# A change to a kernel

A Trainium2 kernel in raw Bass. Each change is traced through the code before it is run; then its result is given, and at the end why.

## The inputs

From the reference program:

~~~python
kernel_name = 'mk_conv_preact_d1_conv_nchw128_r2_94fca1'
~~~

The reference program's inputs, by name, type and shape:

~~~text
x: float32 [4, 64, 128, 128]
L0_conv_w_qkv: float32 [192, 64]
L0_conv_b_qkv: float32 [192]
L0_conv_w_dw: float32 [192, 1, 3, 3]
L0_conv_b_dw: float32 [192]
L0_conv_temperature: float32 [4, 1, 1]
L0_conv_w_mlp: float32 [64, 64]
L0_conv_b_mlp: float32 [64]
L0_conv_w_proj: float32 [64, 64]
L0_conv_b_proj: float32 [64]
~~~

## The kernel

This version passes the check below. Parts that the changes do not touch are left out, as marked.

~~~python
from contextlib import ExitStack
import numpy as np
import concourse.bass as bass
from concourse import mybir
ALU = mybir.AluOpType
ACT = mybir.ActivationFunctionType
F32 = mybir.dt.float32
AX_X = mybir.AxisListType.X
B, C, H, W = 4, 64, 128, 128
HEADS, WS = 4, 8
HW = WS * WS
QKV = 3 * C
P = 2 * C
PAIRS = B // 2
TAPS = 9
EPS = 1e-5
BAND = 2 * WS
BANDS = H // BAND
CHUNKS = PAIRS * BANDS
COLS = W // WS
HALF = C // 2
NW = 4 * COLS
BATCH = 4
BATCHES = COLS // BATCH
STEPS = CHUNKS * BATCHES
PATCH = WS + 2
NPATCH = PATCH * PATCH
EDGES = 9
K = NPATCH + EDGES
FIXED = NPATCH + 3
TOP = FIXED + 3
PIECE = 12
PIECES = QKV // PIECE
WIDE = 2 * BATCH
STAT_ROWS = 512 // W
STATS = H // STAT_ROWS
SPLIT = 16
GATES = 4
BLOCK = P // 4
LOOKS = (2, 2, 1, 1)
NEG = -3.0e38
TAP_ROWS = 32
PX = 2
TILES = P // TAP_ROWS
BUILDS = HW // (PX * TILES)
def band_of(n):
    return n if n < BANDS else CHUNKS - 1 - n
def rows_used(n):
    return TOP if band_of(n) == 0 else K if band_of(n) == BANDS - 1 else FIXED
def units():
    order = [("mean", 0), ("var", 0)]
    order += [("dw", 0, v) for v in range(3 * HALF // SPLIT)]
    for i in range(STEPS):
        fill = fillers(i)
        order += fill[:ahead(i)] + [("gate", j) for j in gates_in(i) if in_unit(j)] + fill[ahead(i):]
    return {name: at for at, name in enumerate(order)}
def fillers(i):
    n, a = i // BATCHES + 1, i % BATCHES
    if n == CHUNKS:
        return []
    if a < 2:
        fill = [("mix", n, g) for g in range(8 * a, 8 * a + 8)]
    else:
        fill = [("dw", n, v) for v in range(3 * (a - 2), 3 * (a - 2) + 3)]
    if (n, a) == (BANDS - 1, 0):
        fill += [("mean", 1)]
    if (n, a) == (BANDS - 1, 1):
        fill += [("var", 1)]
    return fill
def ahead(i):
    return 2 if i % BATCHES < 2 else 1
def gates_in(i):
    n, a = i // BATCHES + 1, i % BATCHES
    if a < 2:
        return (i + 2,)
    return (i + 1, i + 2) if a == 3 and n < CHUNKS else ()
def in_unit(j):
    return j > 1 and j % BATCHES == 1
def beside_scores(j):
    return j + 1 - max(j - 1, 0) // BATCHES
def gelus_in(i):
    a = i % BATCHES
    return (i, i + 1) if a == 2 else gates_in(i) if a == 3 else ()
def looks_until(i):
    return min(i // BATCHES * sum(LOOKS) + sum(LOOKS[:i % BATCHES]), STATS)
def build(nc, x, taps, hot, edges, weights, out):
    with ExitStack() as ctx:
        def sb(name, shape, dt=F32):
            return ctx.enter_context(nc.sbuf_tensor(name, shape, dt))
        def psum(name, shape):
            return ctx.enter_context(nc.psum_tensor(name, shape, F32))
        def sem(name):
            return ctx.enter_context(nc.semaphore(name))
# ... lines 94 to 97 left out
        T = sb("T", [P, BAND + 2, W + 2])
# ... lines 99 to 101 left out
        probs_t = sb("probs_t", [P, WIDE, C])
        v_t = sb("v_t", [P, BATCH * P])
# ... lines 104 to 115 left out
        at = [sum(sizes[:n]) for n in range(len(sizes) + 1)]
        ident, group_mean, mlp, proj_row, w1, other_head, b_mlp, b_proj = (
            consts[:, at[n]:at[n + 1]] for n in range(len(sizes)))
# ... lines 119 to 124 left out
        rest_ps = psum("rest_ps", [P, 4, 512])
        banks = [unit_ps, rest_ps]
        work = [unit_ps[:, 0:2], unit_ps[:, 2:4]]
        quarter = [half[:, 2 * m:2 * m + 2] for half in banks for m in range(2)]
        pair_ps = rest_ps[:, 0:2]
        turn_ps, proj_ps = pair_ps[:, :, 0:2 * P], pair_ps[:, :, 2 * P:]
        score_ps = rest_ps[:, 2:4]
# ... lines 132 to 145 left out
        full = [sem("full0"), sem("full1")]
        free = [sem("free0"), sem("free1")]
        first_full = [sem(f"first_full{m}") for m in range(4)]
        first_free = [sem(f"first_free{m}") for m in range(4)]
        half_ready = sem("half_ready")
        chain = sem("chain")
        built = sem("built")
        dw_ready = sem("dw_ready")
        first_copied = sem("first_copied")
        aggregated = sem("aggregated")
        centred = sem("centred")
        deviated = sem("deviated")
        seen_done = sem("seen_done")
        patches_ready = sem("patches_ready")
        gate_done = sem("gate_done")
        scores_done = sem("scores_done")
        v_t_done = sem("v_t_done")
        mix_done = sem("mix_done")
        proj_done = sem("proj_done")
        masked = sem("masked")
        max_ready = sem("max_ready")
        shifted = sem("shifted")
# ... lines 168 to 172 left out
        v_t_ready = sem("v_t_ready")
        gate_biased = sem("gate_biased")
        gate_ready = sem("gate_ready")
        table_loaded = sem("table_loaded")
        mixed_ready = sem("mixed_ready")
        by_row_in = [sem("by_row_in0"), sem("by_row_in1")]
        out_ready = sem("out_ready")
        number = units()
        halves = x.rearrange("(j b) c h w -> j (b c) h w", j=PAIRS)
        bands = out.rearrange("(j b) c h w -> j (b c) h w", j=PAIRS)
        def wait_full(engine, unit):
            engine.wait_ge(full[number[unit] % 2], number[unit] // 2 + 1)
        def wait_free(engine, unit):
            engine.wait_ge(free[number[unit] % 2], number[unit] // 2 + 1)
        def buffer(unit):
            return number[unit] % 2
        def projected(i):
            return proj_ps if i < STEPS - BATCHES else work[i % 2][:, :, 0:BATCH * HW]
        def band_rows(n):
            top = band_of(n) * BAND - 1
            return max(top, 0), min(top + BAND + 2, H), max(-top, 0)
        def evacuate_first(engine, copy, g):
            engine.wait_ge(first_full[g % 4], g // 4 + 1)
            copy(z[0:NPATCH, :, 4 * g:4 * g + 4].rearrange("p c (b t) -> p c b t", t=2),
                 quarter[g % 4][0:NPATCH, :, 0:2 * QKV].rearrange("p t (b c) -> p c b t", b=2)
                 ).then_inc(first_free[g % 4], 1)
        def evacuate_mix(engine, copy, n, g):
            unit = ("mix", n, g)
            wait_full(engine, unit)
            copy(z[0:NPATCH, :, 4 * g:4 * g + 4].rearrange("p c (b t) -> p c b t", t=2),
                 work[buffer(unit)][0:NPATCH, :, 0:2 * QKV].rearrange("p t (b c) -> p c b t", b=2)
                 ).then_inc(free[buffer(unit)], 1)
        def evacuate_dw(engine, copy, n, v):
            unit = ("dw", n, v)
            if n > 1:
                engine.wait_ge(v_t_done, (n - 1) * BATCHES)
            wait_full(engine, unit)
            kind, at = kind_of(v)
            copy(qkv[:, n % 2, kind, :, at:at + SPLIT],
                 work[buffer(unit)][:].rearrange("p a (c w) -> p w (a c)", w=NW)
                 ).then_inc(free[buffer(unit)], 1)
        def kind_of(v):
            return (2, 0, 1)[v // (HALF // SPLIT)], v % (HALF // SPLIT) * SPLIT
        block = ctx.enter_context(nc.Block())
        @block.sync
        def _(sp):
            def load_t(n):
                sp.wait_ge(patches_ready, n)
                lo, hi, to = band_rows(n)
                sp.dma_start(T[:, to:to + hi - lo, 1:1 + W], halves[n // BANDS, :, lo:hi, :]).then_inc(t_in, 16)
            def prefill(n):
                if n < 2:
                    sp.wait_ge(seen_done, 2 * BANDS)
                else:
                    sp.wait_ge(stored[n % 2], (n // 2) * 16)
                rows = slice(band_of(n) * BAND, (band_of(n) + 1) * BAND)
                sp.dma_start(staged[:, n % 2], halves[n // BANDS, :, rows, :]).then_inc(staged_in[n % 2], 16)
            def load_seen(i):
                for p in range(looks_until(i), looks_until(i + 1)):
                    if p >= 2:
                        sp.wait_ge(seen_done, 2 * BANDS + p - 1)
                    rows = slice(p * STAT_ROWS, (p + 1) * STAT_ROWS)
                    sp.dma_start(seen[:, p % 2], halves[1, :, rows, :]).then_inc(seen_in[p % 2], 16)
            def top_rows(which, p):
                wait_full(sp, ("dw", which * BANDS, 5))
                piece = slice(p * PIECE * NW, (p + 1) * PIECE * NW)
                sp.dma_start(z[FIXED:TOP].rearrange("p c w -> p (c w)")[:, piece],
                             edges[EDGES + 3 * which:EDGES + 3 * which + 3, piece]).then_inc(edges_in, 16)
            def to_rows(j):
                sp.wait_ge(mixed_ready, j + 1)
                if j > 1:
                    sp.wait_ge(proj_done, j - 1)
                for b in range(2):
                    for h in range(2):
                        for t in range(2):
                            here, there = 2 * (h ^ b) + t, 2 * b + h
                            sp.dma_start(by_row[there * BLOCK:(there + 1) * BLOCK, j % 2, t],
                                         gate[here * BLOCK:(here + 1) * BLOCK, j % GATES, b].rearrange(
                                             "p g y -> p (g y)")).then_inc(by_row_in[j % 2], 16)
            def store(n):
                sp.wait_ge(out_ready, (n + 1) * BATCHES)
                rows = slice(band_of(n) * BAND, (band_of(n) + 1) * BAND)
                sp.dma_start(bands[n // BANDS, :, rows, :], staged[:, n % 2]).then_inc(stored[n % 2], 16)
            for n in range(BANDS - 1):
                sp.dma_start(first[n], halves[0, :, n * BAND:(n + 1) * BAND, :]).then_inc(x_in[n], 16)
            sp.dma_start(first[-1][:, 0:BAND // 2], halves[0, :, H - BAND:H - BAND // 2, :]).then_inc(x_in[-1], 16)
            sp.dma_start(first[-1][:, BAND // 2:], halves[0, :, H - BAND // 2:, :]).then_inc(x_last, 16)
            sp.wait_ge(x_last, 16)
            sp.dma_start(z[NPATCH:K].rearrange("p c w -> p (c w)"), edges[0:EDGES]).then_inc(edges_in, 16)
            prefill(0)
            prefill(1)
            load_t(1)
            load_seen(0)
            for i in range(STEPS):
                n, a = i // BATCHES, i % BATCHES
                if i:
                    to_rows(i - 1)
                if a == 0 and n + 2 < CHUNKS:
                    load_t(n + 2)
                if a == 2 and n:
                    store(n - 1)
                if a == 3 and n and n + 1 < CHUNKS:
                    prefill(n + 1)
                load_seen(i + 1)
                if i == STEPS - BATCHES:
                    sp.wait_ge(seen_done, 2 * BANDS + STATS)
                    sp.dma_start(proj, weights[:, sum(sizes):]).then_inc(proj_in, 16)
                if a == 3 and 0 < n % BANDS < 5:
                    for p in range(4):
                        top_rows(n // BANDS, 4 * (n % BANDS - 1) + p)
            last = CHUNKS - 1
            for a in range(BATCHES):
                sp.wait_ge(out_ready, last * BATCHES + a + 1)
                columns = slice(a * BATCH * WS, (a + 1) * BATCH * WS)
                sp.dma_start(bands[PAIRS - 1, :, 0:BAND, columns],
                             staged[:, last % 2, :, columns]).then_inc(stored[last % 2], 16)
            sp.wait_ge(stored[0], 16 * (CHUNKS // 2))
            sp.wait_ge(stored[1], 16 * (CHUNKS // 2 - 1 + BATCHES))
        @block.gpsimd
        def _(pool):
            nc.gpsimd.memset(zeros[:], 0.0).then_inc(zeroed, 1)
        @block.scalar
        def _(act):
            act.dma_start(tap_w, taps).then_inc(taps_in, 16)
            act.dma_start(hot_b, hot).then_inc(hot_in, 16)
            act.dma_start(consts[:], weights[:, 0:sum(sizes)]).then_inc(consts_in, 16)
            def copy(to, of):
                return nc.scalar.activation(to, of, ACT.Copy)
            def evacuate_build(m):
                act.wait_ge(built, m + 1)
                px = PX * TILES
                copy(dw[0:K, :, m * px:(m + 1) * px].rearrange("p c (r x) -> p c r x", x=PX),
                     banks[m % 2][0:K, :, 0:PX * QKV].rearrange("p r (x c) -> p c r x", x=PX)).then_inc(dw_ready, 1)
            def deviation(pair):
                wait_free(act, ("var", pair))
                nc.scalar.activation(small[:, 3:4], small[:, 2:3], ACT.Sqrt).then_inc(deviated, 1)
            def exponent(i):
                act.wait_ge(shifted, i + 1)
                nc.scalar.activation(scores[:], scores[:], ACT.Exp).then_inc(exp_ready, 1)
            def v_up(i):
                act.wait_ge(v_t_done, i + 1)
                if i:
                    act.wait_ge(mix_done, i)
                nc.scalar.activation(v_t[:].rearrange("p (h y) -> p h y", h=2), turn_ps, ACT.Copy).then_inc(v_t_ready, 1)
            def gelu(j):
                if in_unit(j):
                    wait_free(act, ("gate", j))
                else:
                    act.wait_ge(gate_biased, beside_scores(j))
                nc.scalar.activation(gate[:, j % GATES], gate[:, j % GATES], ACT.Gelu).then_inc(gate_ready, 1)
            def exp_table(k):
                if k:
                    act.wait_ge(table_loaded, k)
                nc.scalar.activation(small[:, 7:8], zeros[:, 0:1], ACT.Exp).then_inc(table_loaded, 1)
            for m in range(BUILDS):
                evacuate_build(m)
            act.wait_ge(zeroed, 1)
            nc.scalar.activation(small[:, 6:7], zeros[:, 0:1], ACT.Sqrt)
            act.wait_ge(x_in[0], 16)
            act.wait_ge(x_in[1], 16)
            copy(T[:, 1:, 1:1 + W], loaded[:, 0:BAND + 1]).then_inc(first_copied, 1)
            deviation(0)
            for g in range(0, COLS, 2):
                evacuate_first(act, copy, g)
            evacuate_dw(act, copy, 0, 0)
            evacuate_dw(act, copy, 0, 2)
            gelu(0)
            gelu(1)
            exp_table(0)
            evacuate_dw(act, copy, 0, 4)
            tables = 1
            for i in range(STEPS):
                n, a = i // BATCHES + 1, i % BATCHES
                more = n < CHUNKS
                if a < 2:
                    early = 1 if i and a == 0 else 2
                    if i == 0 or not more:
                        v_up(i)
                    if more:
                        for g in range(early):
                            evacuate_mix(act, copy, n, 8 * a + g)
                    exponent(i)
                    if more:
                        if i and a == 0:
                            evacuate_mix(act, copy, n, 1)
                            evacuate_mix(act, copy, n, 2)
                        if i:
                            v_up(i)
                        for g in range(3 if i and a == 0 else 2, 6):
                            evacuate_mix(act, copy, n, 8 * a + g)
                if a >= 2:
                    if not more:
                        v_up(i)
                    exponent(i)
                    if more:
                        evacuate_dw(act, copy, n, 3 * a - 6)
                        v_up(i)
                if (n, a) == (BANDS - 1, 2):
                    deviation(1)
                now = gelus_in(i)
                for j in now:
                    gelu(j)
                    if more and a == 3 and j == now[0]:
                        evacuate_dw(act, copy, n, 4)
                if more and a == 3:
                    evacuate_dw(act, copy, n, 5)
                if now:
                    exp_table(tables)
                    tables += 1
# ... lines 382 to 387 left out
        def _(dve):
            links = [0]
            def copy(to, of):
                return nc.vector.tensor_copy(to, of)
            def link(ins):
                links[0] += 1
                ins.then_inc(chain, 1)
                dve.wait_ge(chain, links[0])
            def aggregate(pair):
                dve.wait_ge(seen_done, 2 * BANDS + pair * STATS)
                nc.vector.bn_aggr(mean_var[:], stats[:].rearrange("p n k -> p (n k)")).then_inc(aggregated, 1)
            def centre(pair):
                unit = ("mean", pair)
                wait_full(dve, unit)
                mean = norm[:, pair, 0:1]
                nc.vector.tensor_copy(mean, work[buffer(unit)][:, 0, 0:1]).then_inc(free[buffer(unit)], 1)
                wait_free(dve, unit)
                link(nc.vector.tensor_tensor(small[:, 0:1], mean_var[:, 0:1], mean, ALU.subtract))
                nc.vector.scalar_tensor_tensor(small[:, 1:2], small[:, 0:1], small[:, 0:1], mean_var[:, 1:2],
                                               op0=ALU.mult, op1=ALU.add).then_inc(centred, 1)
            def variance(pair):
                unit = ("var", pair)
                wait_full(dve, unit)
                nc.vector.tensor_scalar(small[:, 2:3], work[buffer(unit)][:, 0, 0:1], EPS, None,
                                        ALU.add).then_inc(free[buffer(unit)], 1)
            def normaliser(pair):
                dve.wait_ge(deviated, pair + 1)
                link(nc.vector.reciprocal(small[:, 4:5], small[:, 3:4]))
                link(nc.vector.scalar_tensor_tensor(small[:, 5:6], small[:, 4:5], small[:, 4:5], small[:, 2:3],
                                                    op0=ALU.mult, op1=ALU.mult))
                link(nc.vector.tensor_scalar(small[:, 5:6], small[:, 5:6], -0.5, 1.5, ALU.mult, ALU.add))
                link(nc.vector.tensor_tensor(norm[:, pair, 1:2], small[:, 4:5], small[:, 5:6], ALU.mult))
            def pad(edge, pair):
                size = edge.shape[1] * edge.shape[2]
                over = zeros[:, 0:size] if size <= 2 * (BAND + 2) else zeros[:, 0:1].to_broadcast([P, size])
                over = over.rearrange("p (r c) -> p r c", r=edge.shape[1])
                link(nc.vector.tensor_scalar(edge, over, norm[:, pair, 0:1], None, ALU.add))
            def pads(n):
# ... lines 426 to 440 left out
                if n > 1:
                    wait_full(dve, ("mix", n - 1, COLS - 1))
            def normalise(n, b, at=0, size=COLS):
                pair = n // BANDS
                rows = T[:, b * WS:b * WS + PATCH, at * WS:]
                line = rows.ap[1][0]
                windows = bass.AP(rows.tensor, rows.offset, [rows.ap[0], [WS, size], [line, PATCH], [1, PATCH]])
                last = nc.vector.tensor_scalar(patches[:, b, at:at + size].rearrange("p w (r c) -> p w r c", r=PATCH),
                                               windows, norm[:, pair, 0:1], norm[:, pair, 1:2], ALU.subtract, ALU.mult)
                if b == 1:
                    last.then_inc(patches_ready if at + size == COLS else half_ready, 1)
            def look(p):
                dve.wait_ge(seen_in[p % 2], (p // 2 + 1) * 16)
                nc.vector.bn_stats(stats[:, p], seen[:, p % 2]).then_inc(seen_done, 1)
            def mix(i):
                dve.wait_ge(mix_done, i + 1)
                dve.wait_ge(gate_ready, i + 1)
                held = gate[:, i % GATES].rearrange("p b g y -> p b (g y)")
                nc.vector.tensor_tensor(held, pair_ps[:, :, 0:BATCH * HW], held, ALU.mult).then_inc(mixed_ready, 1)
            def scores_up(i):
                dve.wait_ge(scores_done, i + 1)
# ... lines 462 to 464 left out
                nc.vector.tensor_tensor(scores[:].rearrange("p (h g) d -> p h g d", h=2),
                                        score_ps[:, :, 0:BATCH * C].rearrange("p h (g d) -> p h g d", d=C),
                                        other_head.unsqueeze(1).unsqueeze(1).to_broadcast(over),
                                        ALU.add).then_inc(masked, 1)
                dve.wait_ge(masked, i + 1)
                nc.vector.tensor_reduce(neg_max[:], scores[:], AX_X, ALU.max, negate=True).then_inc(max_ready, 1)
                dve.wait_ge(max_ready, i + 1)
                nc.vector.tensor_tensor(scores[:], scores[:], neg_max[:].unsqueeze(2).to_broadcast([P, WIDE, C]),
                                        ALU.add).then_inc(shifted, 1)
            def gate_up(j):
                if in_unit(j):
                    wait_full(dve, ("gate", j))
                    made, done = work[buffer(("gate", j))][:, :, 0:BATCH * HW], free[buffer(("gate", j))]
                else:
                    dve.wait_ge(gate_done, beside_scores(j))
                    made, done = turn_ps if j == 1 else gate_ps, gate_biased
                if j >= GATES:
                    dve.wait_ge(by_row_in[j % 2], 128 * ((j - GATES) // 2 + 1))
                nc.vector.tensor_tensor(
                    gate[:, j % GATES], made.rearrange("p b (g y) -> p b g y", y=HW),
                    b_mlp.unsqueeze(1).unsqueeze(1).to_broadcast([P, 2, BATCH, HW]), ALU.add).then_inc(done, 1)
            def divide(i):
                dve.wait_ge(exp_ready, i + 1)
                nc.vector.tensor_reduce(total[:], scores[:], AX_X, ALU.add).then_inc(total_ready, 1)
                dve.wait_ge(total_ready, i + 1)
                nc.vector.reciprocal(inv_total[:], total[:]).then_inc(inv_ready, 1)
                dve.wait_ge(inv_ready, i + 1)
                nc.vector.tensor_tensor(scores[:], scores[:], inv_total[:].unsqueeze(2).to_broadcast([P, WIDE, C]),
                                        ALU.mult).then_inc(probs_ready, 1)
            def turn(i):
                dve.wait_ge(probs_ready, i + 1)
                if i:
                    dve.wait_ge(mix_done, i)
                nc.vector.transpose(probs_t[:].rearrange("p w d -> p (w d)"),
                                    scores[:].rearrange("p w d -> p (w d)")).then_inc(probs_t_ready, 1)
            def residual(i):
                n, a = i // BATCHES, i % BATCHES
                dve.wait_ge(proj_done, i + 1)
                if i + 2 < STEPS:
                    dve.wait_ge(v_t_ready, i + 3)
                dve.wait_ge(staged_in[n % 2], (n // 2 + 1) * 16)
                to = staged[:, n % 2, :, a * BATCH * WS:(a + 1) * BATCH * WS].rearrange("p (b r) c -> p b r c", b=2)
                nc.vector.scalar_tensor_tensor(to, projected(i).rearrange("p b (r c) -> p b r c", r=WS),
                                               b_proj, to, op0=ALU.add, op1=ALU.add).then_inc(out_ready, 1)
            dve.wait_ge(taps_in, 16)
            wide = tap_w
# ... lines 511 to 513 left out
            for n in range(BANDS):
                dve.wait_ge(x_in[n], 16)
                for r in range(BAND // STAT_ROWS):
                    if n == BANDS - 1 and r == BAND // STAT_ROWS // 2:
                        dve.wait_ge(x_last, 16)
                    last = nc.vector.bn_stats(stats[:, n * (BAND // STAT_ROWS) + r],
                                              first[n][:, r * STAT_ROWS:(r + 1) * STAT_ROWS])
                last.then_inc(seen_done, 2)
            dve.wait_ge(consts_in, 16)
            aggregate(0)
# ... lines 524 to 534 left out
            normalise(1, 1)
            evacuate_dw(dve, copy, 0, 1)
            gate_up(0)
            gate_up(1)
            evacuate_dw(dve, copy, 0, 3)
            evacuate_dw(dve, copy, 0, 5)
            for i in range(STEPS):
                n, a = i // BATCHES + 1, i % BATCHES
                if i:
                    mix(i - 1)
                if (n, a) == (BANDS - 1, 1):
                    centre(1)
                if (n, a) == (BANDS - 1, 2):
                    variance(1)
                scores_up(i)
                now = gates_in(i)
                for j in now:
                    gate_up(j)
                if n == CHUNKS:
                    residual(i - 2)
                divide(i)
                turn(i)
                if i > 1 and n < CHUNKS:
                    residual(i - 2)
                if i == STEPS - 1:
                    residual(i - 1)
                if n < CHUNKS and a == 2:
                    evacuate_dw(dve, copy, n, 1)
                if (n, a) == (BANDS - 1, 2):
                    normaliser(1)
                if a == 2 and n + 1 < CHUNKS:
                    pads(n + 1)
                    normalise(n + 1, 0)
                if a == 3 and n + 1 < CHUNKS:
                    normalise(n + 1, 1)
                for p in range(looks_until(i), looks_until(i + 1)):
                    look(p)
                if looks_until(i) < STATS <= looks_until(i + 1):
                    aggregate(1)
            mix(STEPS - 1)
            residual(STEPS - 1)
        @block.tensor
        def _(pe):
            def take(unit):
                if number[unit] > 1:
                    pe.wait_ge(free[buffer(unit)], number[unit] // 2)
                return work[buffer(unit)]
            def build_dw(m):
                if m > 1:
                    pe.wait_ge(dw_ready, m - 1)
                for x in range(PX):
                    for r in range(TILES):
                        rows = slice(r * TAP_ROWS, (r + 1) * TAP_ROWS)
                        last = nc.tensor.matmul(banks[m % 2][0:K, r, x * QKV:(x + 1) * QKV],
                                                hot_b[rows, m * PX + x, :], tap_w[rows, 0], start=True, stop=True)
                last.then_inc(built, 1)
            def idle_products(count):
                for _ in range(count):
                    nc.tensor.matmul(rest_ps[:, 0, 0:QKV], group_mean, w1, start=True, stop=True)
            def group_mean_of(pair):
                unit = ("mean", pair)
                to = take(unit)
                pe.wait_ge(aggregated, pair + 1)
                nc.tensor.matmul(to[:, 0, 0:1], group_mean, mean_var[:, 0:1], start=True,
                                 stop=True).then_inc(full[buffer(unit)], 1)
            def group_var_of(pair):
                unit = ("var", pair)
                to = take(unit)
                pe.wait_ge(centred, pair + 1)
                nc.tensor.matmul(to[:, 0, 0:1], group_mean, small[:, 1:2], start=True,
                                 stop=True).then_inc(full[buffer(unit)], 1)
            def mix_channels(n, g):
                unit = ("mix", n, g)
                to = take(unit)
                if g == 0:
                    pe.wait_ge(patches_ready, n + 1)
                mix_group(to, g).then_inc(full[buffer(unit)], 1)
            def mix_group(to, g):
                for b in range(2):
                    for t in range(2):
                        image = slice(t * C, (t + 1) * C)
                        last = nc.tensor.matmul(
                            to[0:NPATCH, t, b * QKV:(b + 1) * QKV],
                            patches[image, b, g], w1[image],
                            start=True, stop=True)
                return last
            def mix_first(g):
                if g >= 4:
                    pe.wait_ge(first_free[g % 4], g // 4)
                if g == 0:
                    pe.wait_ge(half_ready, 1)
                    wait_free(pe, ("mean", 0))
                    wait_free(pe, ("var", 0))
                if g == COLS // 2:
                    pe.wait_ge(patches_ready, 1)
                mix_group(quarter[g % 4], g).then_inc(first_full[g % 4], 1)
            def depthwise(n, v):
                unit = ("dw", n, v)
                to = take(unit)
                if v == 0 and n == 0:
                    for m in range(4):
                        pe.wait_ge(first_free[m], COLS // 4)
                if v == 0 and n:
                    wait_free(pe, ("mix", n, COLS - 2))
                    wait_free(pe, ("mix", n, COLS - 1))
                if v == 0:
                    pe.wait_ge(edges_in, 16 * (1 + PIECES * sum(n >= m for m in (BANDS - 1, CHUNKS - 1))))
                used = rows_used(n)
                kind, at = kind_of(v)
                for m in range(SPLIT):
                    for h in range(2):
                        c = kind * C + h * HALF + at + m
                        last = nc.tensor.matmul(to[h * HW:(h + 1) * HW, m // 8, m % 8 * NW:(m % 8 + 1) * NW],
                                                dw[0:used, c, :], z[0:used, c, :], start=True, stop=True)
                last.then_inc(full[buffer(unit)], 1)
            def fill(units):
                for unit in units:
                    if unit[0] == "mix":
                        mix_channels(*unit[1:])
                    elif unit[0] == "dw":
                        depthwise(*unit[1:])
                    elif unit[0] == "mean":
                        group_mean_of(unit[1])
                    else:
                        group_var_of(unit[1])
            def qkv_of(n):
                wait_free(pe, ("dw", n, 4))
                wait_free(pe, ("dw", n, 5))
            def windows(i, g):
                at = 4 * (i % BATCHES * BATCH + g)
                return qkv[:, i // BATCHES % 2, :, at:at + 4].rearrange("p k w c -> p k (w c)")
            def side(b, h):
                return slice((h ^ b) * HW, (h ^ b) * HW + HW)
            def score(i):
                if i:
                    pe.wait_ge(masked, i)
                pe.wait_ge(gate_biased, max([2] + [beside_scores(j) for m in range(i) for j in gates_in(m)]))
                for g in range(BATCH):
                    q, k = windows(i, g)[:, 0], windows(i, g)[:, 1]
                    for b in range(2):
                        pair = slice(b * C, (b + 1) * C)
                        for h in range(2):
                            rows = slice(h * HW, (h + 1) * HW)
                            last = nc.tensor.matmul(score_ps[pair, h ^ b, g * C:(g + 1) * C], q[rows, pair], k[rows, pair],
                                                    start=True, stop=True)
                last.then_inc(scores_done, 1)
            def gates(j, i):
                to = turn_ps if j == 1 else gate_ps
                if in_unit(j):
                    to = take(("gate", j))
                elif j > 1:
                    pe.wait_ge(masked, i + 1)
                    pe.wait_ge(gate_biased, beside_scores(j) - 1)
                if j == 0 or j // BATCHES > i // BATCHES:
                    wait_free(pe, ("dw", j // BATCHES, 0))
                    wait_free(pe, ("dw", j // BATCHES, 1))
                for g in range(BATCH):
                    for b in range(2):
                        for h in range(2):
                            rows = slice(h * HW, (h + 1) * HW)
                            last = nc.tensor.matmul(to[side(b, h), b, g * HW:(g + 1) * HW],
                                                    windows(j, g)[rows, 2, b * C:(b + 1) * C], mlp[rows],
                                                    start=True, stop=True)
                if in_unit(j):
                    last.then_inc(full[buffer(("gate", j))], 1)
                else:
                    last.then_inc(gate_done, 1)
            def turn_v(i):
                if i:
                    pe.wait_ge(mixed_ready, i)
                else:
                    pe.wait_ge(gate_biased, 2)
                for g in range(BATCH):
                    v = windows(i, g)[:, 2]
                    if i % BATCHES < 2:
                        for h in range(2):
                            rows = slice(h * HW, (h + 1) * HW)
                            last = nc.tensor.matmul(turn_ps[:, h, g * HW:(g + 1) * HW], v[rows], ident[rows, rows],
                                                    start=True, stop=True)
                    else:
                        last = nc.tensor.transpose(turn_ps[:, g // 2, g % 2 * P:(g % 2 + 1) * P], v, ident)
                last.then_inc(v_t_done, 1)
            def turned(i, g, h):
                at = (h * BATCH + g) * HW if i % BATCHES < 2 else (2 * g + h) * HW
                return v_t[:, at:at + HW]
            def apply_probs(i):
                pe.wait_ge(v_t_ready, i + 1)
                pe.wait_ge(probs_t_ready, i + 1)
                if i > 1:
                    pe.wait_ge(out_ready, i - 1)
                for g in range(BATCH):
                    for h in range(2):
                        for b in range(2):
                            rows = slice(b * C, (b + 1) * C)
                            last = nc.tensor.matmul(pair_ps[side(b, h), b, g * HW:(g + 1) * HW],
                                                    probs_t[rows, (h ^ b) * BATCH + g, :], turned(i, g, h)[rows],
                                                    start=True, stop=True)
                last.then_inc(mix_done, 1)
            def project(i):
                pe.wait_ge(by_row_in[i % 2], 128 * (i // 2 + 1))
                if i < STEPS - BATCHES:
                    pe.wait_ge(mixed_ready, i + 2)
                if i:
                    pe.wait_ge(out_ready, i)
                for t in range(2):
                    for b in range(2):
                        rows = slice(b * HW, (b + 1) * HW)
                        last = nc.tensor.matmul(projected(i)[t * C:(t + 1) * C, b, :], proj_row[rows],
                                                by_row[rows, i % 2, t].rearrange("p (g r c) -> p r g c", r=WS, c=WS),
                                                start=True, stop=True)
                last.then_inc(proj_done, 1)
            def project_last(i):
                pe.wait_ge(proj_in, 16)
                pe.wait_ge(mixed_ready, i + 1)
                pe.wait_ge(out_ready, i)
                for b in range(2):
                    last = nc.tensor.matmul(projected(i)[:, b, :], proj[:, b * P:(b + 1) * P],
                                            gate[:, i % GATES, b].rearrange("p g (r c) -> p r g c", c=WS),
                                            start=True, stop=True)
                last.then_inc(proj_done, 1)
            pe.wait_ge(hot_in, 16)
            pe.wait_ge(taps_ready, 2)
            for m in range(BUILDS):
                build_dw(m)
            pe.wait_ge(dw_ready, BUILDS)
            pe.wait_ge(consts_in, 16)
            idle_products(24)
            group_mean_of(0)
            group_var_of(0)
            idle_products(6)
            for g in range(COLS):
                mix_first(g)
            for v in range(3):
                depthwise(0, v)
            gates(0, 0)
            gates(1, 0)
            for v in range(3, 6):
                depthwise(0, v)
            for i in range(STEPS):
                now, units_now = gates_in(i), fillers(i)
                if i == 0:
                    turn_v(i)
                    fill(units_now[:2])
                if i % BATCHES == 0:
                    qkv_of(i // BATCHES)
                score(i)
                fill(units_now[2:4] if i == 0 else units_now[:ahead(i)])
                for j in now:
                    gates(j, i)
                if i > 1:
                    project(i - 2)
                if i:
                    turn_v(i)
                fill(units_now[4 if i == 0 else ahead(i):])
                if i == STEPS - 1:
                    project(i - 1)
                apply_probs(i)
            project_last(STEPS - 1)
_ORDER = ("x", "taps", "hot", "edges", "weights")
def _hot():
    hot = np.zeros((TAP_ROWS, HW, K), np.float32)
    for y in range(WS):
        for x in range(WS):
            at = hot[:, y * WS + x]
            for tap in range(TAPS):
                dy, dx = divmod(tap, 3)
                at[tap, (y + dy) * PATCH + x + dx] = 1
                left, right = x == 0 and dx == 0, x == WS - 1 and dx == 2
                top, bottom = y == 0 and dy == 0, y == WS - 1 and dy == 2
                at[TAPS + tap, NPATCH:] = (1, -left, -right, -top, top and left, top and right,
                                           -bottom, bottom and left, bottom and right)
            at[2 * TAPS, NPATCH] = 1
    return hot.reshape(TAP_ROWS, BUILDS, TILES, PX, K).transpose(2, 0, 1, 3, 4).reshape(P, BUILDS * PX * K)
def _edges():
    w = np.arange(NW)
    g, b = w // 4, w // 2 % 2
    left, right, top, bottom = g == 0, g == COLS - 1, b == 0, b == 1
    top_rows = [top, top & left, top & right]
    rows = [w >= 0, left, right, *top_rows, bottom, bottom & left, bottom & right]
    rows += [w < 0] * 3 + top_rows
    return np.repeat(np.stack(rows)[:, None].astype(np.float32), QKV, 1).reshape(EDGES + 6, QKV * NW)
def _other_head():
    head = np.arange(P) % C // (C // HEADS)
    return np.where(head[:, None] == head[None, :C], 0.0, NEG).astype(np.float32)
def kernel(x, L0_conv_w_qkv, L0_conv_b_qkv, L0_conv_w_dw, L0_conv_b_dw, L0_conv_temperature, L0_conv_w_mlp,
# ... lines 820 to 822 left out
    def everywhere(row):
        return np.broadcast_to(row, (P, row.size))
# ... lines 825 to 855 left out
    for name in _ORDER:
        a = np.ascontiguousarray(arrays[name])
        given[f"in_{name}"] = a
        args.append(nc.dram_tensor(f"in_{name}", a.shape, mybir.dt.from_np(a.dtype), kind="ExternalInput").ap())
    args.append(nc.dram_tensor("out_y", (B, C, H, W), F32, kind="ExternalOutput").ap())
# ... lines 861 to 863 left out
~~~

## The check

Each version is built for the chip and then run in the instruction-level simulator with its race detector on. The run must end, and the outputs must be finite and agree with the reference within bounds. A version can fail by a data race, a semaphore race, a deadlock, NaN or inf, wrong values, a read of memory that it has not written, or a refusal by the build. The simulator fills memory that was never written with NaN and refuses most reads of bytes that still belong to an earlier tile.

## Change 1, to the kernel above

~~~diff
--- before.py
+++ after.py
@@ -53,7 +53,12 @@
     for i in range(STEPS):
         fill = fillers(i)
         order += fill[:ahead(i)] + [("gate", j) for j in gates_in(i) if in_unit(j)] + fill[ahead(i):]
+    order = [name for name in order if not aside(name)]
     return {name: at for at, name in enumerate(order)}
+def aside(unit):
+    return unit[0] == "mix" and unit[2] % 8 == 4
+def asides(i):
+    return 2 * min(i // BATCHES, CHUNKS - 1) + (min(i % BATCHES, 2) if i // BATCHES < CHUNKS - 1 else 0)
 def fillers(i):
     n, a = i // BATCHES + 1, i % BATCHES
     if n == CHUNKS:
@@ -152,6 +157,8 @@
         built = sem("built")
         dw_ready = sem("dw_ready")
         first_copied = sem("first_copied")
+        aside_full = sem("aside_full")
+        aside_free = sem("aside_free")
         aggregated = sem("aggregated")
         centred = sem("centred")
         deviated = sem("deviated")
@@ -187,7 +194,7 @@
         def buffer(unit):
             return number[unit] % 2
         def projected(i):
-            return proj_ps if i < STEPS - BATCHES else work[i % 2][:, :, 0:BATCH * HW]
+            return proj_ps if i < STEPS - BATCHES - 2 else work[i % 2][:, :, 0:BATCH * HW]
         def band_rows(n):
             top = band_of(n) * BAND - 1
             return max(top, 0), min(top + BAND + 2, H), max(-top, 0)
@@ -196,6 +203,10 @@
             copy(z[0:NPATCH, :, 4 * g:4 * g + 4].rearrange("p c (b t) -> p c b t", t=2),
                  quarter[g % 4][0:NPATCH, :, 0:2 * QKV].rearrange("p t (b c) -> p c b t", b=2)
                  ).then_inc(first_free[g % 4], 1)
+        def evacuate_aside(engine, copy, i, n, g):
+            engine.wait_ge(aside_full, asides(i) + 1)
+            copy(z[0:NPATCH, :, 4 * g:4 * g + 4].rearrange("p c (b t) -> p c b t", t=2),
+                 score_ps[0:NPATCH, :, 0:2 * QKV].rearrange("p t (b c) -> p c b t", b=2)).then_inc(aside_free, 1)
         def evacuate_mix(engine, copy, n, g):
             unit = ("mix", n, g)
             wait_full(engine, unit)
@@ -269,17 +280,19 @@
                     to_rows(i - 1)
                 if a == 0 and n + 2 < CHUNKS:
                     load_t(n + 2)
-                if a == 2 and n:
-                    store(n - 1)
-                if a == 3 and n and n + 1 < CHUNKS:
-                    prefill(n + 1)
+                if a == 0 and n > 1:
+                    store(n - 2)
+                if a == 1 and n > 1:
+                    prefill(n)
+                if i == STEPS - 2:
+                    store(CHUNKS - 2)
                 load_seen(i + 1)
+                if a == 1 and 0 < n % BANDS < 5:
+                    for p in range(4):
+                        top_rows(n // BANDS, 4 * (n % BANDS - 1) + p)
                 if i == STEPS - BATCHES:
                     sp.wait_ge(seen_done, 2 * BANDS + STATS)
                     sp.dma_start(proj, weights[:, sum(sizes):]).then_inc(proj_in, 16)
-                if a == 3 and 0 < n % BANDS < 5:
-                    for p in range(4):
-                        top_rows(n // BANDS, 4 * (n % BANDS - 1) + p)
             last = CHUNKS - 1
             for a in range(BATCHES):
                 sp.wait_ge(out_ready, last * BATCHES + a + 1)
@@ -345,21 +358,19 @@
                 n, a = i // BATCHES + 1, i % BATCHES
                 more = n < CHUNKS
                 if a < 2:
-                    early = 1 if i and a == 0 else 2
                     if i == 0 or not more:
                         v_up(i)
                     if more:
-                        for g in range(early):
-                            evacuate_mix(act, copy, n, 8 * a + g)
+                        evacuate_mix(act, copy, n, 8 * a)
+                        evacuate_mix(act, copy, n, 8 * a + 1)
                     exponent(i)
                     if more:
-                        if i and a == 0:
-                            evacuate_mix(act, copy, n, 1)
-                            evacuate_mix(act, copy, n, 2)
                         if i:
                             v_up(i)
-                        for g in range(3 if i and a == 0 else 2, 6):
-                            evacuate_mix(act, copy, n, 8 * a + g)
+                        evacuate_mix(act, copy, n, 8 * a + 2)
+                        evacuate_mix(act, copy, n, 8 * a + 3)
+                        evacuate_aside(act, copy, i, n, 8 * a + 4)
+                        evacuate_mix(act, copy, n, 8 * a + 5)
                 if a >= 2:
                     if not more:
                         v_up(i)
@@ -550,11 +561,11 @@
                 now = gates_in(i)
                 for j in now:
                     gate_up(j)
-                if n == CHUNKS:
+                if n == CHUNKS and not now:
                     residual(i - 2)
                 divide(i)
                 turn(i)
-                if i > 1 and n < CHUNKS:
+                if i > 1 and (n < CHUNKS or now):
                     residual(i - 2)
                 if i == STEPS - 1:
                     residual(i - 1)
@@ -588,9 +599,9 @@
                         last = nc.tensor.matmul(banks[m % 2][0:K, r, x * QKV:(x + 1) * QKV],
                                                 hot_b[rows, m * PX + x, :], tap_w[rows, 0], start=True, stop=True)
                 last.then_inc(built, 1)
-            def idle_products(count):
+            def idle_products(to, count):
                 for _ in range(count):
-                    nc.tensor.matmul(rest_ps[:, 0, 0:QKV], group_mean, w1, start=True, stop=True)
+                    nc.tensor.matmul(to[:, 0, 0:QKV], group_mean, w1, start=True, stop=True)
             def group_mean_of(pair):
                 unit = ("mean", pair)
                 to = take(unit)
@@ -609,6 +620,10 @@
                 if g == 0:
                     pe.wait_ge(patches_ready, n + 1)
                 mix_group(to, g).then_inc(full[buffer(unit)], 1)
+            def mix_aside(i, g):
+                pe.wait_ge(masked, i + 1)
+                pe.wait_ge(gate_biased, max(beside_scores(j) for m in range(i + 1) for j in gates_in(m)))
+                mix_group(score_ps, g).then_inc(aside_full, 1)
             def mix_group(to, g):
                 for b in range(2):
                     for t in range(2):
@@ -647,9 +662,11 @@
                         last = nc.tensor.matmul(to[h * HW:(h + 1) * HW, m // 8, m % 8 * NW:(m % 8 + 1) * NW],
                                                 dw[0:used, c, :], z[0:used, c, :], start=True, stop=True)
                 last.then_inc(full[buffer(unit)], 1)
-            def fill(units):
+            def fill(i, units):
                 for unit in units:
-                    if unit[0] == "mix":
+                    if aside(unit):
+                        mix_aside(i, unit[2])
+                    elif unit[0] == "mix":
                         mix_channels(*unit[1:])
                     elif unit[0] == "dw":
                         depthwise(*unit[1:])
@@ -668,6 +685,8 @@
             def score(i):
                 if i:
                     pe.wait_ge(masked, i)
+                if asides(i):
+                    pe.wait_ge(aside_free, asides(i))
                 pe.wait_ge(gate_biased, max([2] + [beside_scores(j) for m in range(i) for j in gates_in(m)]))
                 for g in range(BATCH):
                     q, k = windows(i, g)[:, 0], windows(i, g)[:, 1]
@@ -705,18 +724,10 @@
                 else:
                     pe.wait_ge(gate_biased, 2)
                 for g in range(BATCH):
-                    v = windows(i, g)[:, 2]
-                    if i % BATCHES < 2:
-                        for h in range(2):
-                            rows = slice(h * HW, (h + 1) * HW)
-                            last = nc.tensor.matmul(turn_ps[:, h, g * HW:(g + 1) * HW], v[rows], ident[rows, rows],
-                                                    start=True, stop=True)
-                    else:
-                        last = nc.tensor.transpose(turn_ps[:, g // 2, g % 2 * P:(g % 2 + 1) * P], v, ident)
+                    last = nc.tensor.transpose(turn_ps[:, g // 2, g % 2 * P:(g % 2 + 1) * P], windows(i, g)[:, 2], ident)
                 last.then_inc(v_t_done, 1)
-            def turned(i, g, h):
-                at = (h * BATCH + g) * HW if i % BATCHES < 2 else (2 * g + h) * HW
-                return v_t[:, at:at + HW]
+            def turned(g, h):
+                return v_t[:, (2 * g + h) * HW:(2 * g + h + 1) * HW]
             def apply_probs(i):
                 pe.wait_ge(v_t_ready, i + 1)
                 pe.wait_ge(probs_t_ready, i + 1)
@@ -727,12 +738,12 @@
                         for b in range(2):
                             rows = slice(b * C, (b + 1) * C)
                             last = nc.tensor.matmul(pair_ps[side(b, h), b, g * HW:(g + 1) * HW],
-                                                    probs_t[rows, (h ^ b) * BATCH + g, :], turned(i, g, h)[rows],
+                                                    probs_t[rows, (h ^ b) * BATCH + g, :], turned(g, h)[rows],
                                                     start=True, stop=True)
                 last.then_inc(mix_done, 1)
             def project(i):
                 pe.wait_ge(by_row_in[i % 2], 128 * (i // 2 + 1))
-                if i < STEPS - BATCHES:
+                if i < STEPS - BATCHES - 2:
                     pe.wait_ge(mixed_ready, i + 2)
                 if i:
                     pe.wait_ge(out_ready, i)
@@ -758,10 +769,10 @@
                 build_dw(m)
             pe.wait_ge(dw_ready, BUILDS)
             pe.wait_ge(consts_in, 16)
-            idle_products(24)
+            idle_products(rest_ps, 24)
             group_mean_of(0)
             group_var_of(0)
-            idle_products(6)
+            idle_products(rest_ps, 6)
             for g in range(COLS):
                 mix_first(g)
             for v in range(3):
@@ -772,20 +783,25 @@
                 depthwise(0, v)
             for i in range(STEPS):
                 now, units_now = gates_in(i), fillers(i)
+                last_chunk = i // BATCHES == CHUNKS - 1
                 if i == 0:
                     turn_v(i)
-                    fill(units_now[:2])
+                    fill(i, units_now[:2])
                 if i % BATCHES == 0:
                     qkv_of(i // BATCHES)
                 score(i)
-                fill(units_now[2:4] if i == 0 else units_now[:ahead(i)])
+                fill(i, units_now[2:4] if i == 0 else units_now[:ahead(i)])
+                if last_chunk:
+                    turn_v(i)
                 for j in now:
                     gates(j, i)
                 if i > 1:
                     project(i - 2)
-                if i:
+                if i and not last_chunk:
                     turn_v(i)
-                fill(units_now[4 if i == 0 else ahead(i):])
+                fill(i, units_now[4 if i == 0 else ahead(i):])
+                if last_chunk:
+                    idle_products(work[(i + 1) % 2], 9)
                 if i == STEPS - 1:
                     project(i - 1)
                 apply_probs(i)
~~~

### Trace

1. Hunks in order.
 - `units` drops `aside` units (mix g = 4 and 12); `asides(i)` counts them.
 - New semaphores `aside_full`, `aside_free`.
 - `projected` uses `work[i % 2]` from i = 58 instead of 60 (COLS 16, BATCHES 4, CHUNKS 16, STEPS 64).
 - `evacuate_aside` reads `score_ps` and writes `z`.
 - SP: `store`, `prefill` and `top_rows` move.
 - ACT: the order of mix evacuations changes.
 - DVE: `residual` moves in steps 60 and 61.
 - PE: `idle_products` takes a target; `mix_aside`; `score` waits `aside_free`; `turn_v` always transposes; `turned` has one layout; `project` threshold 58; in the last chunk `turn_v` comes early and 9 idle products are added.

2. Numbering. Do the PE issue order and `number` still agree? `fill` sends `aside(unit)` to `mix_aside`, which never calls `take`. The rest follow `fill[:ahead]`, gates, `fill[ahead:]`. At i = 0 the PE splits 2, 2, rest, and no in-unit gate exists there (j = 2). Lookups by unit name in printed lines use g = 14, 15 or non-aside g. Buffers alternate over the shortened list, and `take` waits `free >= number // 2`, so increments on one buffer stay serialised. Agreement holds.

3. Aside counts. i = 0: `asides` 0, evacuation waits `aside_full` 1. i = 1: waits 2. i = 4: 2*1+0, waits 3. i = 57: 2*14+1 = 29, waits 30. PE issues one at each a < 2 step of chunks 0..14, 30 in all. `score(1)` waits `aside_free` 1, `score(2)` waits 2, `score(4)` 2, `score(60)` 30. All reachable.

4. Does `mix_aside` overwrite live scores or gates? It writes `score_ps[0:100, t, 0:384]`, two banks. `masked >= i+1` is incremented by the `tensor_tensor` that reads `score_ps`. The `gate_ps` definition is left out; `gates` waiting on `masked` suggests the same banks. The second wait covers it: at i = 0, `beside_scores(2)` = 3, so `gate_up(2)` has finished; at i = 4, j = 6 gives 6, with j = 5 in a unit and j = 4 giving 5. The gate matmuls of step i precede index 4 of `fillers`, so they lie before the aside on PE. The following `score(i+1)` waits for the ACT read through `aside_free`, and later `gates` sit behind that `score`. No other engine meets ACT in those banks.

5. `z` ordering. Evacuating the aside writes `z` columns of g = 4 or 12; earlier depthwise reads are PE matmuls ahead of the aside, and the Trainium skill's page "TensorE: Matmul & The Clock Gate" states that matmuls complete in program order. For the next read, `depthwise(n, 0)` waits only for mixes 14 and 15, so is g = 12 covered? It runs at a = 2, after `score(i)` waited `aside_free >= 2*(n-1)+2`. Covered explicitly. `patches` overwrite: the printed `wait_full` on mix 15 of n-1 follows both asides on PE.

6. Deadlock at a < 2. ACT: mixes 8a, 8a+1, `exponent`, `v_up`, 2, 3, aside, 5. PE: score, two mixes, gate, project, turn_v, then 2, 3, aside, 5, 6, 7, apply. Mix 2 needs mix 0's buffer, released before `exponent`; mix 5 needs mix 2's buffer. Evacuation of 6 and 7 is not in the printed ACT lines; lines 382 to 387 are left out and unchanged. At i = 4 mix 0 and 1 need dw 4 and 5 freed; ACT does that at the end of step 3. Mix 0 also needs `patches_ready` 3, from `normalise(2, 1)` in DVE step 3. At i = 25 mix 9 shares `mean`'s buffer; `centre(1)` runs after `mix(24)`, whose `apply_probs(24)` is already issued. The aside needs `masked` and `gate_up`, both before `divide` on DVE. No ring forms.

7. `turn_v`. The transpose puts g at bank g//2, column (g%2)*128; `v_up` flattens to g*128, and `turned` reads (2g+h)*64. The offsets match. Output is fp32 [128,128] inside `turn_ps` columns 0:256. The operands `windows(i, g)[:, 2]` are [128, 4*32] and `ident` is the full one already used at a >= 2. Legal.

8. SP. `store(n-2)` at step 4n waits out_ready 4(n-1), past by then. `prefill(n)` at 4n+1 waits `stored[n%2] >= 16*(n//2)`: n = 2 wants 16, after store(0). `residual(8)` at step 10 waits `staged_in[0]` 32. Last: store(13) at 60, prefill(15) at 61, `residual(60)` at step 62, `store(14)` at i = 62 needing out_ready 60, i.e. `residual(59)` in step 61. Final counts: `stored[0]` 8 stores, `stored[1]` 7 plus 4. They agree. `top_rows` at n = 1..4 and 9..12 still waits dw(0,5) or dw(8,5) full; dw(8,5) is issued at step 31, the wait at 37. Rows 103:106 are next read at chunks 7 and 15, behind the `edges_in` totals.

9. `projected` at 58 and 59. `project(58)` runs at i = 60 into `work[0]`. The last units are dw3, gate 61, dw4, dw5 of step 59; `qkv_of(15)` at i = 60 waits dw4 and dw5 free, one per buffer, hence everything earlier. `project(59)` at 61 uses `work[1]` alike. Dropping `mixed_ready i+2` for them: it kept PE off `pair_ps` banks while `mix` read; `work` is in `unit_ps`, so it is not needed.

10. Early `turn_v(60)` now precedes `project(58)`. Could it hit `residual(57)` reading `proj_ps` in the same banks? `apply_probs(59)`, earlier on PE, waits `out_ready` 58, which includes `residual(57)`. `mixed_ready` 60 covers `mix(59)`, and `v_t_ready` 60 there covers `v_up(59)`. Later residuals read `work`. That closes it.

11. Idle products. i = 60 writes `work[1]`, already free. i = 61 writes `work[0]`: `project(59)` waited out_ready 59, so `residual(58)` has read it. i = 62 writes `work[1]`: out_ready 60 covers `residual(59)`. i = 63 writes `work[0]`: out_ready 61 covers `residual(60)`. `project(62)` then waits 62, and `project_last(63)` into `work[1]` waits 63. Each following project overwrites with `start=True`.

12. Tail liveness. Step 60: `residual(58)` after `turn` needs proj_done 59 and v_t_ready 61; ACT runs `v_up(60)` first. Step 62: `residual(60)` before `divide` needs `project(60)`, which needs to_rows(60) at SP step 61 and out_ready 60, done in DVE step 61; its v_t_ready 63 comes from `v_up(62)`, ahead of `exponent(62)`. Step 63: `project(61)`, `residual(61)`, then `project(62)` with to_rows(62) after `mix(62)`, then `residual(62)` and `mix(63)`. All progress.

13. Weighing. No fault was found. The riskiest new access is the aside's write and read of the score banks; `pe.wait_ge(masked, i + 1)`, the `gate_biased` wait and `pe.wait_ge(aside_free, asides(i))` close it. The remaining doubt is the unprinted `gate_ps` and lines 382 to 387. The forecast is a pass.

Verdict before the run: it passes the check (chance of passing: 88 in 100).

### Result

The version passed the check.

## Why change 1 passed

A near version failed with a data race:

~~~text
PsumBankConflict: PSUM bank conflict (core 0): PE WRITE(rest_ps) and the earlier Activation READ(rest_ps) both use PSUM bank 4, partitions 0-31, and nothing orders them: the earlier instruction is Activation instruction #555 and engine PE is only synchronized with Activation instructions through #553.
Prior Instruction I-2162 : ACT Activation wait:S[mix_done]>=60 out=[dt.float32@v_t_set:[[512, 128], [1, 512]]] in=[dt.float32@rest_ps_set:[[2048, 128], [512, 2], [1, 256]], 0, 1, 0] func=ActivationFunctionType.Copy  update:S[v_t_ready]++1
[cut]
~~~

From that version to this one:

~~~diff
--- before.py
+++ after.py
@@ -195,5 +195,5 @@
             return number[unit] % 2
         def projected(i):
-            return proj_ps if i < STEPS - BATCHES else work[i % 2][:, :, 0:BATCH * HW]
+            return proj_ps if i < STEPS - BATCHES - 2 else work[i % 2][:, :, 0:BATCH * HW]
         def band_rows(n):
             top = band_of(n) * BAND - 1
@@ -744,5 +744,5 @@
             def project(i):
                 pe.wait_ge(by_row_in[i % 2], 128 * (i // 2 + 1))
-                if i < STEPS - BATCHES:
+                if i < STEPS - BATCHES - 2:
                     pe.wait_ge(mixed_ready, i + 2)
                 if i:
~~~

The weakest place is the last chunk, where `turn_v(i)` now precedes `project(i - 2)` on PE. `turn_ps` is columns 0:256 and `proj_ps` the remaining columns of the same two banks of `rest_ps`. Before the change, `project(58)` came before `turn_v(60)`, so `v_up(60)` had nothing to read until the projection was done: it waits for `v_t_done` 61. With the new order `v_up(60)` can still be reading while `project(58)` writes, and no PE wait before that write needs `v_t_ready` 61; only `apply_probs(60)` does, later.

The near version kept `i < STEPS - BATCHES`, 60, so projections 58 and 59 stayed in `proj_ps`. Its message names the ACT read: a Copy of 2 x 256 columns into `v_t` waiting `mix_done` 60, which is `v_up(60)`. The PE write is only named as `rest_ps`, bank 4; likely it is `project(58)`.

With `STEPS - BATCHES - 2`, 58, both go to `work[i % 2]`, in `unit_ps`, which `qkv_of(15)` has by then found free.

The message decides by bank and partitions. The Trainium skill's PSUM page agrees: ACT and PE on one bank and quadrant collide even at disjoint columns. Chip behaviour of either version is not run.

The trace in hindsight. The forecast was right. Step 9 decided it: it places projections 58 and 59 in `unit_ps` and finds both buffers free through `qkv_of(15)`. Step 10 considered the early `turn_v(60)` only against `residual(57)`, `mix(59)` and `v_up(59)`; the pair that the near version hit, `v_up(60)` reading against `project(58)` writing, was never asked about, and step 13 called the aside the riskiest access. Steps 4 and 6 rested on left-out lines for `gate_ps` and for the evacuation of mixes 6 and 7; the pass settles in the simulator that neither breaks this version.

To carry over. When a matmul producer is moved ahead of another PE write, check its consumer's read on the other engine against that write by PSUM bank and quadrant, even where the columns are disjoint.
